# A change to a kernel

A Trainium2 kernel in Tile for eight cores. Each change is traced through the code before it is run; then its result is given, and at the end why.

## The inputs

The reference program's inputs, by name, type and shape, before any split over the cores:

~~~text
x: bfloat16 [128, 128, 256]
adj: bfloat16 [128, 128, 128]
L0_gnn_w_se: bfloat16 [3, 256]
L0_gnn_b_se: bfloat16 [3]
L0_gnn_conv1_w: bfloat16 [256, 256, 1]
L0_gnn_bn1_g: bfloat16 [256]
L0_gnn_bn1_b: bfloat16 [256]
L0_gnn_bn1_m: bfloat16 [256]
L0_gnn_bn1_v: bfloat16 [256]
L0_gnn_conv2_w: bfloat16 [256, 256, 17]
L0_gnn_bn2_g: bfloat16 [256]
L0_gnn_bn2_b: bfloat16 [256]
L0_gnn_bn2_m: bfloat16 [256]
L0_gnn_bn2_v: bfloat16 [256]
L0_gnn_w_msg: bfloat16 [256, 256]
L0_gnn_b_msg: bfloat16 [256]
L0_gnn_w_ih: bfloat16 [768, 512]
L0_gnn_b_ih: bfloat16 [768]
L0_gnn_w_hh: bfloat16 [768, 256]
L0_gnn_b_hh: bfloat16 [768]
L1_gnn_W1: bfloat16 [5, 256, 512]
L1_gnn_b1: bfloat16 [5, 512]
L1_gnn_W2: bfloat16 [5, 512, 256]
L1_gnn_b2: bfloat16 [5, 256]
L1_gnn_fusion_w: bfloat16 [5]
~~~

## The kernel

This version passes the check below. Parts that the changes do not touch are left out, as marked.

~~~python
import ml_dtypes
import numpy as np
from concourse import bass, mybir
from concourse.libnrt import PhysicalAddress, get_dma_mask_from_physical, logical_to_physical_core_id
BF = mybir.dt.bfloat16
F32 = mybir.dt.float32
ACT = mybir.ActivationFunctionType
ALU = mybir.AluOpType
AX = mybir.AxisListType
AXES = ("core_a", "core_b", "hbm")
GROUPS = [list(range(25)), [0, 1, 2, 3, 4, 5, 6, 7, 8], [0, 9, 10, 11, 12, 13, 14],
          [6, 7, 8, 12, 13, 14], [3, 4, 5, 9, 10, 11]]
RUNS = []
for _g in GROUPS:
    runs = []
    for i, v in enumerate(_g):
        if runs and runs[-1][0] + runs[-1][2] == v:
            runs[-1][2] += 1
        else:
            runs.append([v, i, 1])
    RUNS.append(runs)
NG = [len(g) for g in GROUPS]
OFF = [0, 128]
for _n in NG[1:]:
    OFF.append(OFF[-1] + 4 * _n)
NCOL = OFF[5]
NB = NCOL - 128
def input_shard_spec():
    return {"x": (AXES, None, None), "adj": (AXES, None, None),
            "L0_gnn_conv2_w": ("core_a", "core_b", None)}
def _consts():
    ident = np.eye(128, dtype=np.float32)
    mask = np.zeros((128, 5, 4, 32), np.float32)
    sel = np.zeros((128, 4, NB), np.float32)
    mem = np.zeros((128, 5, 128), np.float32)
    ind = np.zeros((128, NCOL), np.float32)
    eye25 = np.zeros((128, 32), np.float32)
    eye5 = np.zeros((128, 8), np.float32)
    for j in range(4):
        for n in range(25):
            eye25[32 * j + n, n] = 1
    for g, idx in enumerate(GROUPS):
        eye5[g, g] = 1
        for j in range(4):
            for n in idx:
                for m in idx:
                    mask[32 * j + n, g, j, m] = 1
                mem[g, g, 32 * j + n] = 1
            if g:
                for i, n in enumerate(idx):
                    sel[32 * j + n, g - 1, OFF[g] - 128 + j * NG[g] + i] = 1
        ind[g, OFF[g]:OFF[g + 1]] = 1
    parts = [("ident", ident), ("mask", mask.reshape(128, -1)), ("sel", sel.reshape(128, -1)),
             ("mem", mem.reshape(128, -1)), ("ind", ind), ("eye25", eye25), ("eye5", eye5)]
    offs, o = {}, 0
    for nme, a in parts:
        offs[nme] = (o, a.shape[1])
        o += a.shape[1]
    return np.concatenate([a for _, a in parts], 1).astype(ml_dtypes.bfloat16), offs
def kernel(tc, ins, outs):
    nc = tc.nc
    out = outs[0][:, :, :]
    ins = {k: v[(slice(None),) * len(v.shape)] for k, v in ins.items()}
    V, S, P, T = nc.vector, nc.scalar, nc.gpsimd, nc.tensor
    POOL = mybir.EngineType.Pool
    table, offs = _consts()
    tab = nc.inline_tensor(table, name="ktab")
    from contextlib import ExitStack
    with ExitStack() as st:
        cp = st.enter_context(tc.sbuf_pool(name="const", bufs=1))
        dp = st.enter_context(tc.tile_pool(name="dram", bufs=1, space=bass.MemoryType.DRAM))
        gm = dp.tile([8, 16, 128, 256], BF, name="gm")
        W = cp.tile([128, 8, 18, 128], BF, name="W")
        cc = st.enter_context(tc.collective(replica_groups=[list(range(8))],
                                            shared_outs=[gm[:, :, :, :], W[:]], sems=7))
        ct = cp.tile([128, table.shape[1]], BF, name="ct")
        om = cp.tile([128, 4, 4, 256], BF, name="om")
        hT = cp.tile([128, 2, 16, 128], BF, name="hT")
        nmpT = cp.tile([128, 2, 16, 128], BF, name="nmpT")
        hx = cp.tile([128, 2, 4, 16, 36], BF, name="hx")
        sgp = st.enter_context(tc.sbuf_pool(name="sig", bufs=2))
        ai = cp.tile([128, 4, 32], BF, name="ai")
        vec = cp.tile([64, 128], BF, name="vec")
        whT = cp.tile([128, 2, 768], BF, name="whT")
        wiT = cp.tile([128, 4, 768], BF, name="wiT")
        s1s = ExitStack()
        sg = s1s.enter_context(tc.sbuf_pool(name="stage", bufs=1))
        wk = s1s.enter_context(tc.sbuf_pool(name="work", bufs=2))
        ps = s1s.enter_context(tc.psum_pool(name="ps", bufs=8))
        def bank(dtype=F32):
            return ps.tile([128, 512 if dtype == F32 else 1024], dtype, name="bank", tag="bank")
        def cst(n):
            o, w = offs[n]
            return ct[:, o:o + w]
        adjs = sg.tile([128, 16, 128], BF, name="adjs")
        c2n = sg.tile([128, 128 * 17], BF, name="c2n")
        c1n = sg.tile([128, 2, 256], BF, name="c1n")
        wmn = sg.tile([128, 2, 256], BF, name="wmn")
        wsn = sg.tile([4, 256], BF, name="wsn")
        whn = sg.tile([128, 6, 256], BF, name="whn")
        win = sg.tile([128, 6, 512], BF, name="win")
        xr = ins["x"].rearrange("(g j) (q n) c -> j n g q c", j=4, q=4)
        def ldx(eng, g0, g1):
            for g, j in ((g, j) for g in range(g0, g1) for j in range(4)):
                eng.dma_start(out=om[32 * j:32 * j + 32, :, g], in_=xr[j, :, g])
        nc.sync.dma_start(out=ct[:, 0:128], in_=tab[:, 0:128])
        S.dma_start(out=c2n[:], in_=ins["L0_gnn_conv2_w"].rearrange("o c k -> o (c k)"))
        ldx(nc.sync, 0, 1)
        S.dma_start(out=c1n[:], in_=ins["L0_gnn_conv1_w"].rearrange("(t p) c k -> p t (c k)", p=128))
        S.dma_start(out=wmn[:], in_=ins["L0_gnn_w_msg"].rearrange("(t p) c -> p t c", p=128))
        ldx(nc.sync, 1, 2)
# ... lines 112 to 118 left out
        NV = r
# ... lines 120 to 124 left out
        P.dma_start(out=wsn[0:3, :], in_=ins["L0_gnn_w_se"][:, :])
        bmsg = cp.tile([1, 256], BF, name="bmsg")
        P.dma_start(out=bmsg[:], in_=ins["L0_gnn_b_msg"].unsqueeze(0))
        bse = cp.tile([128, 3], BF, name="bse")
        P.dma_start(out=bse[:], in_=ins["L0_gnn_b_se"].partition_broadcast(128))
        for n, k in vs2:
            ldv(n, k)
        fw = cp.tile([128, 5], BF, name="fw")
        P.dma_start(out=fw[:], in_=ins["L1_gnn_fusion_w"].partition_broadcast(128))
        b2 = cp.tile([5, 256], BF, name="b2")
        P.dma_start(out=b2[:], in_=ins["L1_gnn_b2"][:, :])
        S.dma_start(out=adjs[:], in_=ins["adj"].rearrange("b n m -> n b m"))
        ldx(nc.sync, 2, 4)
        nc.sync.dma_start(out=whn[:], in_=ins["L0_gnn_w_hh"].rearrange("(t p) c -> p t c", p=128))
        nc.sync.dma_start(out=win[:], in_=ins["L0_gnn_w_ih"].rearrange("(t p) c -> p t c", p=128))
        nc.sync.dma_start(out=ct[:, 128:], in_=tab[:, 128:])
        ident = cst("ident")
        ones = cp.tile([1, 128], BF, name="ones")
        mh = cp.tile([128, 8], F32, name="mh")
        LR = [(sg.tile([128, 4, 128], BF, name=f"Lt{i}"), sg.tile([128, 4, 128], BF, name=f"Rt{i}"))
              for i in range(2)]
        P.memset(mh[:], -0.5)
        P.memset(ones[:], 1.0)
        P.memset(hx[:, :, :, :, 0:2], 0.0)
        P.memset(hx[:, :, :, :, 34:36], 0.0)
        for Lt, Rt in LR:
            P.memset(Lt[:], 0.0)
            P.memset(Rt[:], 0.0)
            P.memset(Lt[:, :, 9:11], 1.0)
            P.memset(Rt[:, :, 11:13], 1.0)
        def rsq(dst, src, eps):
            if eps is not None:
                P.tensor_scalar(out=dst, in0=src, scalar1=eps, scalar2=None, op0=ALU.add)
            P.tensor_tensor(out=dst, in0=dst, in1=mh[:, 0:dst.shape[1]], op=ALU.pow)
        c2T = sg.tile([128, 18, 128], BF, name="c2T")
        c2v = c2n[:].rearrange("p (c k) -> p c k", k=17)
        for k0 in (0, 8, 16):
            kn = min(8, 17 - k0)
            b = bank(BF)
            for k in range(kn):
                T.transpose(b[:, k * 128:k * 128 + 128], c2v[:, :, k0 + k], ident)
            V.tensor_copy(c2T[:, k0:k0 + kn, :].rearrange("p a b -> p (a b)"), b[:, 0:kn * 128])
        Wl = sg.tile([128, 36, 128], BF, name="Wl")
        w01 = sg.tile([128, 9, 128], BF, name="w01")
        wsu = sg.tile([128, 3, 128], BF, name="wsu")
        wsu2 = sg.tile([128, 3, 128], BF, name="wsu2")
        taps = c2T[:].rearrange("p (j e) c -> p e j c", e=2)
        ev, od = taps[:, 0], taps[:, 1]
        def tt(o, a, b_, op, eng=V):
            eng.tensor_tensor(out=o, in0=a, in1=b_, op=op)
        def ts(o, a, s, eng=V):
            eng.tensor_scalar(out=o, in0=a, scalar1=s, scalar2=None, op0=ALU.mult)
        def wset(base, h, su, n):
            ts(Wl[:, base:base + n], h[:, 0:3 * n:3], 2.0)
            ts(Wl[:, base + 3:base + 3 + n], h[:, 2:3 * n:3], -2.0)
            tt(su[:, 0:n], h[:, 0:3 * n:3], h[:, 2:3 * n:3], ALU.add)
            tt(Wl[:, base + 6:base + 6 + n], su[:, 0:n], h[:, 1:3 * n:3], ALU.add)
            tt(Wl[:, base + 9:base + 9 + n], su[:, 0:n], h[:, 1:3 * n:3], ALU.subtract)
        tt(w01[:, 0:8], ev[:, 0:8], od[:, 0:8], ALU.add)
        V.tensor_copy(w01[:, 8], ev[:, 8])
        wset(0, ev, wsu, 3)
        wset(12, w01, wsu2, 3)
        wset(24, od, wsu, 2)
        ts(Wl[:, 26], od[:, 6], 2.0)
        ts(Wl[:, 29], od[:, 7], -2.0)
        tt(wsu2[:, 2], od[:, 6], od[:, 7], ALU.add)
        ts(Wl[:, 32], wsu2[:, 2], 2.0)
        P.memset(Wl[:, 35], 0.0)
        snd = sg.tile([128, 18, 128], BF, name="snd")
        pid = V.partition_id()
        V.tensor_copy(snd[:], Wl[:, bass.ds((pid % 2) * 18, 18), :])
        inc = cc.remote_dma_broadcast_einops(W[:].rearrange("p r m c -> p r (m c)"),
                                             snd[:].rearrange("p m c -> p (m c)"),
                                             remote_sem=cc.sems[0], repeat="R p f -> S p R f")
        cc.wait_inc(cc.sems[0], inc, acquire=[W[:]])
        def Wm(t, c, m):
            return W[:, t * 4 + c * 2 + m // 18, m % 18, :]
        c1T = cp.tile([128, 2, 256], BF, name="c1T")
        wmT = cp.tile([128, 2, 256], BF, name="wmT")
        wsT = cp.tile([128, 2, 4], BF, name="wsT")
        vt = cp.tile([128, NV], F32, name="vt")
# ... lines 206 to 219 left out
        def vcol(n, k):
            return vt[:, vrow[n]:vrow[n] + k]
        def bn(L):
            sc = cp.tile([128, 2], F32, name=L + "sc")
            bi = cp.tile([128, 2], F32, name=L + "bi")
            rsq(sc[:], vcol(L + "_v", 2), 1e-5)
            tt(sc[:], sc[:], vcol(L + "_g", 2), ALU.mult)
            tt(bi[:], sc[:], vcol(L + "_m", 2), ALU.mult)
            tt(bi[:], vcol(L + "_b", 2), bi[:], ALU.subtract)
            return sc, bi
        s1, bi1 = bn("L0_gnn_bn1")
        def stage1(g):
            bsl = slice(4 * g, 4 * g + 4)
            stt = wk.tile([128, 4, 6], F32, name="stt")
            mv = wk.tile([128, 4, 2], F32, name="mv")
            rs = wk.tile([128, 4], F32, name="rs")
            xn = wk.tile([128, 4, 256], BF, name="xn")
# ... lines 237 to 249 left out
            for c in range(2):
                S.activation(hT[:, c, bsl, :].rearrange("p j (q n) -> p q j n", q=4),
                             b[:, c * 512:c * 512 + 512].rearrange("p (q j n) -> p q j n", q=4, j=4), ACT.Relu)
            for t in range(2):
                b = bank()
                for c in range(2):
                    T.matmul(b[:], lhsT=c1T[:, c, t * 128:t * 128 + 128],
                             rhs=hT[:, c, bsl, :].rearrange("p j n -> p (j n)"), start=c == 0, stop=c == 1)
                S.activation(hx[:, t, :, bsl, 2:34].rearrange("p r j v -> p j v r"),
                             b[:].rearrange("p (j v r) -> p j v r", j=4, r=4), ACT.Relu,
                             bias=bi1[:, t:t + 1], scale=s1[:, t:t + 1])
            msg = wk.tile([128, 4, 256], BF, name="msg")
            for h in range(2):
                b = bank()
                for q in range(2):
                    j = 2 * h + q
                    for c in range(2):
                        T.matmul(b[:, q * 256:q * 256 + 256], lhsT=hT[:, c, 4 * g + j, :],
                                 rhs=wmT[:, c, :], start=c == 0, stop=False)
                    T.matmul(b[:, q * 256:q * 256 + 256], lhsT=ones[:], rhs=bmsg[:], start=False, stop=True)
                S.activation(msg[:, 2 * h:2 * h + 2, :], b[:].rearrange("p (j n) -> p j n", j=2), ACT.Relu)
            b = bank()
            for j in range(4):
                for c in range(2):
                    T.matmul(b[:, j * 4:j * 4 + 3], lhsT=hT[:, c, 4 * g + j, :],
                             rhs=wsT[:, c, 0:3], start=c == 0, stop=c == 1)
            Lt, Rt = LR[g % 2]
            sf = wk.tile([128, 4, 3], F32, name="sf")
            sq = wk.tile([128, 4, 3], F32, name="sq")
            nq = wk.tile([128, 4], F32, name="nq")
# ... lines 280 to 289 left out
            ts(Lt[:, :, 3:6], Rt[:, :, 0:3], 2.0)
            ts(Lt[:, :, 6:9], Rt[:, :, 3:6], 2.0)
            V.tensor_copy(Lt[:, :, 11:13], Rt[:, :, 9:11])
            b = bank(BF)
            for j in range(4):
                T.transpose(b[:, j * 128:j * 128 + 128], Lt[:, j, :], ident)
                T.transpose(b[:, 512 + j * 128:512 + j * 128 + 128], Rt[:, j, :], ident)
            LRT = wk.tile([128, 1024], BF, name="LRT")
            V.tensor_copy(LRT[:], b[:])
            bg = bank()
            for j in range(4):
                T.matmul(bg[:, j * 128:j * 128 + 128], lhsT=LRT[:, j * 128:j * 128 + 128],
                         rhs=LRT[:, 512 + j * 128:512 + j * 128 + 128], start=True, stop=True)
            E = wk.tile([128, 512], BF, name="E")
            S.activation(E[:], bg[:], ACT.Exp)
            ba = bank(BF)
            for j in range(4):
                T.transpose(ba[:, j * 128:j * 128 + 128], adjs[:, 4 * g + j, :], ident)
            AT = wk.tile([128, 512], BF, name="AT")
            tt(AT[:], E[:], ba[:, 0:512], ALU.mult)
            for t in range(2):
                b = bank()
                for j in range(4):
                    T.matmul(b[:, j * 128:j * 128 + 128], lhsT=msg[:, j, t * 128:t * 128 + 128],
                             rhs=AT[:, j * 128:j * 128 + 128], start=True, stop=True)
                S.activation(nmpT[:, t, bsl, :], b[:].rearrange("p (j n) -> p j n", j=4), ACT.Copy)
        for g in range(4):
            stage1(g)
        sig = {}
        def signals(q):
            sAC = sgp.tile([128, 2, 2, 2, 16, 12], BF, name="sAC")
            SGac = sgp.tile([128, 3, 2, 2, 2, 16, 11], BF, name="SGac")
            SGb = sgp.tile([128, 3, 2, 2, 16, 11], BF, name="SGb")
            sig[q] = (sAC, SGac, SGb)
            h = hx[:, :, :, :, 8 * q:8 * q + 12]
            we = 11 if q == 3 else 12
            if q == 3:
                P.memset(sAC[:, 1, :, 1, :, 11:12], 0.0)
            for par in range(2):
                tt(sAC[:, 0, :, par], h[:, :, 2 * par], h[:, :, 2 * par + 1], ALU.subtract)
            tt(sAC[:, 1, :, 0], h[:, :, 1], h[:, :, 2], ALU.subtract)
            tt(sAC[:, 1, :, 1, :, 0:we], h[:, :, 3, :, 0:we],
               hx[:, :, 0, :, 8 * q + 1:8 * q + 1 + we], ALU.subtract)
            a, an = slice(0, 11), slice(1, 12)
            for eng, e, o, dst in (
                    (V, sAC[:, :, :, 0].rearrange("p s c b v -> p (s c) b v"),
                     sAC[:, :, :, 1].rearrange("p s c b v -> p (s c) b v"),
                     [[SGac[:, k, :, :, par].rearrange("p s c b v -> p (s c) b v") for par in range(2)]
                      for k in range(3)]),
                    (P, h[:, :, 1], h[:, :, 3],
                     [[SGb[:, k, :, par] for par in range(2)] for k in range(3)])):
                tt(dst[0][0], e[:, :, :, a], e[:, :, :, an], ALU.subtract, eng)
                tt(dst[0][1], o[:, :, :, a], o[:, :, :, an], ALU.subtract, eng)
                tt(dst[1][1], o[:, :, :, a], e[:, :, :, an], ALU.add, eng)
                tt(dst[2][1], o[:, :, :, a], e[:, :, :, an], ALU.subtract, eng)
                tt(dst[1][0], e[:, :, :, a], o[:, :, :, a], ALU.add, eng)
                tt(dst[2][0], e[:, :, :, a], o[:, :, :, a], ALU.subtract, eng)
        signals(0)
        b = bank(BF)
        T.transpose(b[:, 0:NV - 8], vec[0:NV, :], ident[0:NV, 8:NV]) if False else \
            T.transpose(b[:, 0:NV], vec[0:NV, :], ident[0:NV, 0:NV])
        V.tensor_copy(vt[:, 8:NV], b[:, 8:NV])
        s2, bi2 = bn("L0_gnn_bn2")
        s2h = cp.tile([128, 2], F32, name="s2h")
        ts(s2h[:], s2[:], 0.5)
        brz = cp.tile([128, 4], F32, name="brz")
# ... lines 356 to 358 left out
        for c in range(2):
            b = bank(BF)
            for t in range(6):
                T.transpose(b[:, t * 128:t * 128 + 128], whn[:, t, c * 128:c * 128 + 128], ident)
            S.activation(whT[:, c, :], b[:, 0:768], ACT.Copy)
        for c in range(4):
            b = bank(BF)
            for t in range(6):
                T.transpose(b[:, t * 128:t * 128 + 128], win[:, t, c * 128:c * 128 + 128], ident)
            S.activation(wiT[:, c, :], b[:, 0:768], ACT.Copy)
        av = adjs[:].rearrange("p (g j) m -> p j g m", j=4)
        for j in range(4):
            P.tensor_copy(ai[32 * j:32 * j + 32], av[0:32, j, :, 0:32])
        tt(ai[:], ai[:], cst("eye25").unsqueeze(1).to_broadcast([128, 4, 32]), ALU.add, P)
        s1s.close()
        wk = st.enter_context(tc.sbuf_pool(name="work2", bufs=2, reuse_waits="tile"))
        l1p = st.enter_context(tc.sbuf_pool(name="l1", bufs=1, reuse_waits="tile"))
        ps = st.enter_context(tc.psum_pool(name="ps2", bufs=3, reuse_waits="tile"))
        w1 = l1p.tile([128, 5, 2, 512], BF, name="w1")
        w2 = l1p.tile([128, 5, 4, 256], BF, name="w2")
# ... lines 379 to 381 left out
        BDT = l1p.tile([128, 5, 4, 128], BF, name="BDT")
        T0 = l1p.tile([128, 4, 128], BF, name="T0")
        TB = l1p.tile([128, 4, 4, 128], BF, name="TB")
        def mbank(tag, dtype=F32):
            return ps.tile([128, 512 if dtype == F32 else 1024], dtype, name=tag, tag=tag,
                           bufs=2 if tag == "ms" else 3)
        xcs = {}
        def conv(q, t):
            if t == 0:
                xcs[q] = wk.tile([128, 2, 512], BF, name="xc")
            banks = []
            for si, base in (("A", 0), ("B", 12), ("C", 24)):
                b = mbank("cv")
                banks.append(b)
                def mov(kind, off, c):
                    sAC, SGac, SGb = sig[q]
                    par, v = off & 1, off >> 1
                    if kind == "s":
                        return sAC[:, 1, c, par, :, v:v + 8]
                    k = "USD".index(kind)
                    if si == "B":
                        return SGb[:, k, c, par, :, v:v + 8]
                    return SGac[:, k, 0 if si == "A" else 1, c, par, :, v:v + 8]
# ... lines 405 to 420 left out
            A, B, C = banks
            PQ = wk.tile([128, 2, 4, 128], F32, name="PQ", bufs=1)
            R = wk.tile([128, 2, 2, 128], F32, name="R", bufs=1)
            z = wk.tile([128, 4, 128], F32, name="z", bufs=1)
            tmp = wk.tile([128, 512], F32, name="ctmp", bufs=1)
            Bs = wk.tile([128, 512], F32, name="Bs", bufs=1)
# ... lines 427 to 438 left out
        def gru(q, t):
            qs = slice(32 * q, 32 * q + 32)
            if t == 0:
                oTs[q] = wk.tile([128, 2, 512], BF, name="oT")
            xc, oT = xcs[q], oTs[q]
            gi = [xc[:, 0], xc[:, 1], nmpT[:, 0, :, qs], nmpT[:, 1, :, qs]]
            gh = [hT[:, 0, :, qs], hT[:, 1, :, qs]]
            def mm(parts, blk):
                b = mbank("gr")
                lst = []
# ... lines 449 to 455 left out
            rr = wk.tile([128, 512], BF, name="rr", bufs=1)
            zz = wk.tile([128, 512], BF, name="zz", bufs=1)
            tq = wk.tile([128, 512], F32, name="tq", bufs=1)
            nn = wk.tile([128, 512], BF, name="nn", bufs=1)
            dd = wk.tile([128, 512], BF, name="dd", bufs=1)
# ... lines 461 to 474 left out
        xm = l1p.tile([128, 4, 256], F32, name="xm")
        def outp(q):
            oT = oTs[q]
            b = mbank("ms", BF)
            for g in range(4):
                for t in range(2):
                    T.transpose(b[:, g * 256 + t * 128:g * 256 + t * 128 + 128],
                                oT[:, t, g * 128:g * 128 + 128], ident)
            bv = b[:].rearrange("p (g c) -> p g c", g=4)
            tt(xm[:] if q == 0 else om[:, q], om[:, q], bv, ALU.add)
        mk = cst("mask").rearrange("p (g j m) -> p g j m", g=5, j=4)
        sel = cst("sel").rearrange("p (g c) -> p g c", g=4)
        mem = cst("mem").rearrange("p (g c) -> p g c", g=5)
        wf = l1p.tile([128, 5], F32, name="wf")
        b2w = l1p.tile([5, 256], BF, name="b2w")
        def prep0():
            wmax = l1p.tile([128, 1], F32, name="wmax")
            wsum = l1p.tile([128, 1], F32, name="wsum")
# ... lines 493 to 497 left out
            wd = l1p.tile([5, 5], F32, name="wd")
            wc = l1p.tile([5, 1], F32, name="wc")
            tt(wd[:], wf[0:5, :], cst("eye5")[0:5, 0:5], ALU.mult)
            V.tensor_reduce(out=wc[:], in_=wd[:], axis=AX.X, op=ALU.add)
            ts(b2w[:], b2[:], wc[:])
        def prep(q):
            bd = l1p.tile([128, 5, 4, 32], F32, name="bd")
            bdb = l1p.tile([128, 5, 128], BF, name="bdb")
            dg = l1p.tile([128, 5], F32, name="dg", bufs=2)
            iz = l1p.tile([128, 5], F32, name="iz", bufs=2)
            tt(bd[:], mk, ai[:, q, :].unsqueeze(1).unsqueeze(1).to_broadcast([128, 5, 4, 32]), ALU.mult, P)
            V.tensor_reduce(out=dg[:], in_=bd[:], axis=AX.XY, op=ALU.add)
            V.tensor_scalar(out=iz[:], in0=dg[:], scalar1=0.0, scalar2=None, op0=ALU.is_equal)
            tt(dg[:], dg[:], iz[:], ALU.add)
            rsq(dg[:], dg[:], None)
            tt(dg[:], dg[:], iz[:], ALU.subtract)
            dgb = dg[:].unsqueeze(2).to_broadcast([128, 5, 128])
            tt(bdb[:], bd[:].rearrange("p g j m -> p g (j m)"), dgb, ALU.mult, P)
            b = mbank("ms", BF)
            for g in range(5):
                T.transpose(b[:, g * 128:g * 128 + 128], bdb[:, g, :], ident)
            tt(BDT[:, :, q, :], b[:, 0:640].rearrange("p (g n) -> p g n", g=5), dgb, ALU.mult)
            ts(T0[:, q], BDT[:, 0, q, :], wf[:, 0:1], P)
            b = mbank("ms")
            for g in range(1, 5):
                T.matmul(b[0:NB, (g - 1) * 128:g * 128], lhsT=sel[:, g - 1, :], rhs=BDT[:, g, q, :],
                         start=True, stop=True)
            tt(TB[0:NB, q], b[0:NB, :].rearrange("p (g n) -> p g n", g=4),
               wf[0:NB, 1:5].unsqueeze(2).to_broadcast([NB, 4, 128]), ALU.mult)
        GO = [0]
        for n in [32] + NG[1:]:
            GO.append(GO[-1] + 16 * n)
        xa = l1p.tile([128, 2, GO[5]], BF, name="xa")
        h1 = l1p.tile([128, 4, GO[5]], BF, name="h1")
        SA = l1p.tile([128, 4, 256], BF, name="SA")
        SB = l1p.tile([128, 4, 256], BF, name="SB")
        sbt = l1p.tile([128, 2, 4, NB], BF, name="sbt")
        h2 = l1p.tile([128, 4, 256], BF, name="h2")
        NW = [32] + NG[1:]
        def l1_ln():
            stt = l1p.tile([128, 4, 6], F32, name="stt1")
            mv = l1p.tile([128, 4, 2], F32, name="mv1")
            rs = l1p.tile([128, 4], F32, name="rs1")
            nm = l1p.tile([128, 4], F32, name="nm1")
# ... lines 542 to 565 left out
        def l1_h1(e):
            b = mbank("ms")
            b_ = mbank("ms")
            for g in range(5):
                d = b[:] if g == 0 else b_[:, GO[g] - 512:GO[g + 1] - 512]
                for c in range(2):
                    T.matmul(d, lhsT=w1[:, g, c, e * 128:e * 128 + 128], rhs=xa[:, c, GO[g]:GO[g + 1]],
                             start=c == 0, stop=c == 1)
                S.activation(h1[:, e, GO[g]:GO[g + 1]], d, ACT.Relu, bias=vt[:, b1c + g * 4 + e:b1c + g * 4 + e + 1])
        def l1_sa(h):
            b = mbank("ms")
            for k in range(2):
                q = 2 * h + k
                for e in range(4):
                    T.matmul(b[:, k * 256:k * 256 + 256], lhsT=h1[:, e, q * 128:q * 128 + 128], rhs=w2[:, 0, e, :],
                             start=e == 0, stop=e == 3)
            S.activation(SA[:, 2 * h:2 * h + 2], b[:].rearrange("p (k c) -> p k c", k=2), ACT.Copy)
        def l1_sb(t):
            b = mbank("ms")
            for g in range(1, 5):
                for e in range(4):
                    T.matmul(b[:, GO[g] - 512:GO[g + 1] - 512], lhsT=w2[:, g, e, t * 128:t * 128 + 128],
                             rhs=h1[:, e, GO[g]:GO[g + 1]], start=e == 0, stop=e == 3)
            for g in range(1, 5):
                S.activation(sbt[:, t, :, OFF[g] - 128:OFF[g + 1] - 128],
                             b[:, GO[g] - 512:GO[g + 1] - 512].rearrange("p (q n) -> p q n", q=4), ACT.Copy)
# ... lines 592 to 597 left out
        def l1_agg(q):
            for g0, g1 in ((0, 2), (2, 4), (4, 5)):
                b = mbank("ms")
                for g in range(g0, g1):
                    d = b[:, (g - g0) * 256:(g - g0) * 256 + 256]
                    if g == 0:
                        T.matmul(d, lhsT=T0[:, q, :], rhs=SA[:, q], start=True, stop=False)
                    else:
                        T.matmul(d, lhsT=TB[0:NB, q, g - 1, :], rhs=SB[0:NB, q], start=True, stop=False)
                    T.matmul(d, lhsT=mem[0:5, g, :], rhs=b2w[:], start=False, stop=True)
                    V.scalar_tensor_tensor(out=om[:, 0, q, :] if g == 4 else xm[:, q], in0=d, scalar=0.0,
                                           in1=xm[:, q], op0=ALU.max, op1=ALU.add)
        gmv = gm[:, :, :, :].rearrange("r (g j) (q n) c -> r q j n g c", j=4, q=4)
        def to_root(i, pieces, first=False):
            for arm in tc.SwitchCoreId([POOL]):
                rank = arm.logical % 8
                if rank == 0:
                    if first:
                        cc.wait_entry_barrier(synchronizes=[gm[:, :, :, :]])
                    continue
                root = logical_to_physical_core_id(arm.logical - rank, arm.node_id_4)
                pa = PhysicalAddress.from_phys(root, node_id=arm.node_id_4)
                for (q, g0, g1) in pieces:
                    cc.remote_dma(gmv[rank, q, :, :, g0:g1, :], om[:, q, g0:g1, :], remote_sem=cc.sems[i],
                                  pid=pa.pnc, routing_id=pa.rid,
                                  dma_engine_mask=get_dma_mask_from_physical(arm.pa.phys, root))
        ov = out.rearrange("(r b) n c -> r b n c", r=8)
        ovj = out.rearrange("(r g j) (q n) c -> r q j n g c", r=8, j=4, q=4)
        def own(q, g0, g1):
            for j in range(4):
                nc.sync.dma_start(out=ovj[0, q, j, :, g0:g1], in_=om[32 * j:32 * j + 32, q, g0:g1, :])
        def collect(i, q, g0, g1):
            bs, ns = slice(4 * g0, 4 * g1), slice(32 * q, 32 * q + 32)
            for arm in tc.SwitchCoreId([POOL, mybir.EngineType.SP]):
                if arm.logical % 8:
                    continue
                ne = sum(bin(get_dma_mask_from_physical(
                    logical_to_physical_core_id(arm.logical + r, arm.node_id_4), arm.pa.phys)).count("1")
                    for r in range(1, 8))
                cc.wait_inc(cc.sems[i], ne, acquire=[gm[:, bs, ns, :]])
                nc.sync.dma_start(out=ov[1:8, bs, ns, :], in_=gm[1:8, bs, ns, :])
        prep0()
        conv(0, 0)
        signals(1)
        prep(0)
        conv(0, 1)
        prep(1)
        signals(2)
        conv(1, 0)
        gru(0, 0)
        prep(2)
        conv(1, 1)
        gru(0, 1)
        outp(0)
        prep(3)
        l1_ln()
        signals(3)
        conv(2, 0)
        for q in range(4):
            l1_xa(q)
        gru(1, 0)
        l1_h1(0)
        l1_h1(1)
        conv(2, 1)
        l1_h1(2)
        l1_h1(3)
        gru(1, 1)
        outp(1)
        l1_sa(0)
        l1_sa(1)
        l1_sb(0)
        l1_sb(1)
        to_root(1, [(1, 0, 4)], first=True)
        own(1, 0, 4)
        conv(3, 0)
        l1_sbt()
        gru(2, 0)
        l1_agg(0)
        l1_agg(1)
        conv(3, 1)
        l1_agg(2)
        l1_agg(3)
        gru(2, 1)
        outp(2)
        to_root(2, [(0, 0, 4)])
        own(0, 0, 4)
        to_root(3, [(2, 0, 4)])
        own(2, 0, 4)
        collect(1, 1, 0, 4)
        gru(3, 0)
        gru(3, 1)
        outp(3)
        to_root(4, [(3, 0, 4)])
        own(3, 0, 4)
        collect(2, 0, 0, 4)
        collect(3, 2, 0, 4)
        collect(4, 3, 0, 4)
~~~

## The check

Each version is built for the chip and then run in the instruction-level simulator with its race detector on. The run must end, and the outputs must be finite and agree with the reference within bounds. A version can fail by a data race, a semaphore race, a deadlock, NaN or inf, wrong values, a read of memory that it has not written, or a refusal by the build. The simulator fills memory that was never written with NaN and refuses most reads of bytes that still belong to an earlier tile. Tile gives a tile its slot at its first write; tiles of one tag take their slots in the order in which the code first writes them, while other ready work may be reordered; a deadlock over slots is found when the kernel is built.

## Change 1, to the kernel above

~~~diff
--- before.py
+++ after.py
@@ -30,28 +30,28 @@
             "L0_gnn_conv2_w": ("core_a", "core_b", None)}
 def _consts():
     ident = np.eye(128, dtype=np.float32)
-    mask = np.zeros((128, 5, 4, 32), np.float32)
+    mask = np.zeros((128, 5, 32), np.float32)
+    jmask = np.zeros((128, 4, 32), np.float32)
     sel = np.zeros((128, 4, NB), np.float32)
     mem = np.zeros((128, 5, 128), np.float32)
-    ind = np.zeros((128, NCOL), np.float32)
     eye25 = np.zeros((128, 32), np.float32)
     eye5 = np.zeros((128, 8), np.float32)
     for j in range(4):
         for n in range(25):
             eye25[32 * j + n, n] = 1
+        jmask[32 * j:32 * j + 32, j] = 1
     for g, idx in enumerate(GROUPS):
         eye5[g, g] = 1
         for j in range(4):
             for n in idx:
                 for m in idx:
-                    mask[32 * j + n, g, j, m] = 1
+                    mask[32 * j + n, g, m] = 1
                 mem[g, g, 32 * j + n] = 1
             if g:
                 for i, n in enumerate(idx):
                     sel[32 * j + n, g - 1, OFF[g] - 128 + j * NG[g] + i] = 1
-        ind[g, OFF[g]:OFF[g + 1]] = 1
-    parts = [("ident", ident), ("mask", mask.reshape(128, -1)), ("sel", sel.reshape(128, -1)),
-             ("mem", mem.reshape(128, -1)), ("ind", ind), ("eye25", eye25), ("eye5", eye5)]
+    parts = [("ident", ident), ("mask", mask.reshape(128, -1)), ("jmask", jmask.reshape(128, -1)), ("sel", sel.reshape(128, -1)),
+             ("mem", mem.reshape(128, -1)), ("eye25", eye25), ("eye5", eye5)]
     offs, o = {}, 0
     for nme, a in parts:
         offs[nme] = (o, a.shape[1])
@@ -104,11 +104,11 @@
             for g, j in ((g, j) for g in range(g0, g1) for j in range(4)):
                 eng.dma_start(out=om[32 * j:32 * j + 32, :, g], in_=xr[j, :, g])
         nc.sync.dma_start(out=ct[:, 0:128], in_=tab[:, 0:128])
-        S.dma_start(out=c2n[:], in_=ins["L0_gnn_conv2_w"].rearrange("o c k -> o (c k)"))
         ldx(nc.sync, 0, 1)
         S.dma_start(out=c1n[:], in_=ins["L0_gnn_conv1_w"].rearrange("(t p) c k -> p t (c k)", p=128))
+        S.dma_start(out=c2n[:], in_=ins["L0_gnn_conv2_w"].rearrange("o c k -> o (c k)"))
         S.dma_start(out=wmn[:], in_=ins["L0_gnn_w_msg"].rearrange("(t p) c -> p t c", p=128))
-        ldx(nc.sync, 1, 2)
+        ldx(nc.sync, 1, 4)
         vs = [("L0_gnn_bn1_v", 2), ("L0_gnn_bn1_g", 2), ("L0_gnn_bn1_b", 2), ("L0_gnn_bn1_m", 2)]
         vs2 = [("L0_gnn_bn2_g", 2), ("L0_gnn_bn2_b", 2), ("L0_gnn_bn2_m", 2), ("L0_gnn_bn2_v", 2),
                ("L0_gnn_b_ih", 6), ("L0_gnn_b_hh", 6), ("L1_gnn_b1", 20)]
@@ -133,72 +133,70 @@
         P.dma_start(out=fw[:], in_=ins["L1_gnn_fusion_w"].partition_broadcast(128))
         b2 = cp.tile([5, 256], BF, name="b2")
         P.dma_start(out=b2[:], in_=ins["L1_gnn_b2"][:, :])
-        S.dma_start(out=adjs[:], in_=ins["adj"].rearrange("b n m -> n b m"))
-        ldx(nc.sync, 2, 4)
+        nc.sync.dma_start(out=adjs[:], in_=ins["adj"].rearrange("b n m -> n b m"))
         nc.sync.dma_start(out=whn[:], in_=ins["L0_gnn_w_hh"].rearrange("(t p) c -> p t c", p=128))
         nc.sync.dma_start(out=win[:], in_=ins["L0_gnn_w_ih"].rearrange("(t p) c -> p t c", p=128))
         nc.sync.dma_start(out=ct[:, 128:], in_=tab[:, 128:])
         ident = cst("ident")
         ones = cp.tile([1, 128], BF, name="ones")
-        mh = cp.tile([128, 8], F32, name="mh")
-        LR = [(sg.tile([128, 4, 128], BF, name=f"Lt{i}"), sg.tile([128, 4, 128], BF, name=f"Rt{i}"))
-              for i in range(2)]
+        mh = cp.tile([128, 20], F32, name="mh")
+        LR = [sg.tile([128, 2, 4, 32], BF, name=f"LR{i}") for i in range(2)]
         P.memset(mh[:], -0.5)
         P.memset(ones[:], 1.0)
         P.memset(hx[:, :, :, :, 0:2], 0.0)
         P.memset(hx[:, :, :, :, 34:36], 0.0)
-        for Lt, Rt in LR:
-            P.memset(Lt[:], 0.0)
-            P.memset(Rt[:], 0.0)
-            P.memset(Lt[:, :, 9:11], 1.0)
-            P.memset(Rt[:, :, 11:13], 1.0)
+        for L_ in LR:
+            P.memset(L_[:], 0.0)
+            P.memset(L_[:, 0, :, 9:11], 1.0)
+            P.memset(L_[:, 1, :, 11:13], 1.0)
         def rsq(dst, src, eps):
             if eps is not None:
                 P.tensor_scalar(out=dst, in0=src, scalar1=eps, scalar2=None, op0=ALU.add)
             P.tensor_tensor(out=dst, in0=dst, in1=mh[:, 0:dst.shape[1]], op=ALU.pow)
+        def tt(o, a, b_, op, eng=V):
+            eng.tensor_tensor(out=o, in0=a, in1=b_, op=op)
+        def ts(o, a, s, eng=V):
+            eng.tensor_scalar(out=o, in0=a, scalar1=s, scalar2=None, op0=ALU.mult)
         c2T = sg.tile([128, 18, 128], BF, name="c2T")
-        c2v = c2n[:].rearrange("p (c k) -> p c k", k=17)
-        for k0 in (0, 8, 16):
-            kn = min(8, 17 - k0)
-            b = bank(BF)
-            for k in range(kn):
-                T.transpose(b[:, k * 128:k * 128 + 128], c2v[:, :, k0 + k], ident)
-            V.tensor_copy(c2T[:, k0:k0 + kn, :].rearrange("p a b -> p (a b)"), b[:, 0:kn * 128])
         Wl = sg.tile([128, 36, 128], BF, name="Wl")
         w01 = sg.tile([128, 9, 128], BF, name="w01")
         wsu = sg.tile([128, 3, 128], BF, name="wsu")
         wsu2 = sg.tile([128, 3, 128], BF, name="wsu2")
-        taps = c2T[:].rearrange("p (j e) c -> p e j c", e=2)
-        ev, od = taps[:, 0], taps[:, 1]
-        def tt(o, a, b_, op, eng=V):
-            eng.tensor_tensor(out=o, in0=a, in1=b_, op=op)
-        def ts(o, a, s, eng=V):
-            eng.tensor_scalar(out=o, in0=a, scalar1=s, scalar2=None, op0=ALU.mult)
-        def wset(base, h, su, n):
-            ts(Wl[:, base:base + n], h[:, 0:3 * n:3], 2.0)
-            ts(Wl[:, base + 3:base + 3 + n], h[:, 2:3 * n:3], -2.0)
-            tt(su[:, 0:n], h[:, 0:3 * n:3], h[:, 2:3 * n:3], ALU.add)
-            tt(Wl[:, base + 6:base + 6 + n], su[:, 0:n], h[:, 1:3 * n:3], ALU.add)
-            tt(Wl[:, base + 9:base + 9 + n], su[:, 0:n], h[:, 1:3 * n:3], ALU.subtract)
-        tt(w01[:, 0:8], ev[:, 0:8], od[:, 0:8], ALU.add)
-        V.tensor_copy(w01[:, 8], ev[:, 8])
-        wset(0, ev, wsu, 3)
-        wset(12, w01, wsu2, 3)
-        wset(24, od, wsu, 2)
-        ts(Wl[:, 26], od[:, 6], 2.0)
-        ts(Wl[:, 29], od[:, 7], -2.0)
-        tt(wsu2[:, 2], od[:, 6], od[:, 7], ALU.add)
-        ts(Wl[:, 32], wsu2[:, 2], 2.0)
-        P.memset(Wl[:, 35], 0.0)
         snd = sg.tile([128, 18, 128], BF, name="snd")
         pid = V.partition_id()
-        V.tensor_copy(snd[:], Wl[:, bass.ds((pid % 2) * 18, 18), :])
-        inc = cc.remote_dma_broadcast_einops(W[:].rearrange("p r m c -> p r (m c)"),
-                                             snd[:].rearrange("p m c -> p (m c)"),
-                                             remote_sem=cc.sems[0], repeat="R p f -> S p R f")
-        cc.wait_inc(cc.sems[0], inc, acquire=[W[:]])
         def Wm(t, c, m):
             return W[:, t * 4 + c * 2 + m // 18, m % 18, :]
+        def weights():
+            c2v = c2n[:].rearrange("p (c k) -> p c k", k=17)
+            for k0 in (0, 8, 16):
+                kn = min(8, 17 - k0)
+                b = bank(BF)
+                for k in range(kn):
+                    T.transpose(b[:, k * 128:k * 128 + 128], c2v[:, :, k0 + k], ident)
+                V.tensor_copy(c2T[:, k0:k0 + kn, :].rearrange("p a b -> p (a b)"), b[:, 0:kn * 128])
+            taps = c2T[:].rearrange("p (j e) c -> p e j c", e=2)
+            ev, od = taps[:, 0], taps[:, 1]
+            def wset(base, h, su, n):
+                S.activation(Wl[:, base:base + n], h[:, 0:3 * n:3], ACT.Copy, scale=2.0)
+                S.activation(Wl[:, base + 3:base + 3 + n], h[:, 2:3 * n:3], ACT.Copy, scale=-2.0)
+                tt(su[:, 0:n], h[:, 0:3 * n:3], h[:, 2:3 * n:3], ALU.add)
+                tt(Wl[:, base + 6:base + 6 + n], su[:, 0:n], h[:, 1:3 * n:3], ALU.add)
+                tt(Wl[:, base + 9:base + 9 + n], su[:, 0:n], h[:, 1:3 * n:3], ALU.subtract)
+            tt(w01[:, 0:8], ev[:, 0:8], od[:, 0:8], ALU.add)
+            V.tensor_copy(w01[:, 8], ev[:, 8])
+            wset(0, ev, wsu, 3)
+            wset(12, w01, wsu2, 3)
+            wset(24, od, wsu, 2)
+            S.activation(Wl[:, 26], od[:, 6], ACT.Copy, scale=2.0)
+            S.activation(Wl[:, 29], od[:, 7], ACT.Copy, scale=-2.0)
+            tt(wsu2[:, 2], od[:, 6], od[:, 7], ALU.add)
+            S.activation(Wl[:, 32], wsu2[:, 2], ACT.Copy, scale=2.0)
+            P.memset(Wl[:, 35], 0.0)
+            V.tensor_copy(snd[:], Wl[:, bass.ds((pid % 2) * 18, 18), :])
+            inc = cc.remote_dma_broadcast_einops(W[:].rearrange("p r m c -> p r (m c)"),
+                                                 snd[:].rearrange("p m c -> p (m c)"),
+                                                 remote_sem=cc.sems[0], repeat="R p f -> S p R f")
+            cc.wait_inc(cc.sems[0], inc, acquire=[W[:]])
         c1T = cp.tile([128, 2, 256], BF, name="c1T")
         wmT = cp.tile([128, 2, 256], BF, name="wmT")
         wsT = cp.tile([128, 2, 4], BF, name="wsT")
@@ -228,7 +226,8 @@
             tt(bi[:], vcol(L + "_b", 2), bi[:], ALU.subtract)
             return sc, bi
         s1, bi1 = bn("L0_gnn_bn1")
-        def stage1(g):
+        st_ = [dict() for _ in range(4)]
+        def stA(g):
             bsl = slice(4 * g, 4 * g + 4)
             stt = wk.tile([128, 4, 6], F32, name="stt")
             mv = wk.tile([128, 4, 2], F32, name="mv")
@@ -250,30 +249,15 @@
             for c in range(2):
                 S.activation(hT[:, c, bsl, :].rearrange("p j (q n) -> p q j n", q=4),
                              b[:, c * 512:c * 512 + 512].rearrange("p (q j n) -> p q j n", q=4, j=4), ACT.Relu)
-            for t in range(2):
-                b = bank()
-                for c in range(2):
-                    T.matmul(b[:], lhsT=c1T[:, c, t * 128:t * 128 + 128],
-                             rhs=hT[:, c, bsl, :].rearrange("p j n -> p (j n)"), start=c == 0, stop=c == 1)
-                S.activation(hx[:, t, :, bsl, 2:34].rearrange("p r j v -> p j v r"),
-                             b[:].rearrange("p (j v r) -> p j v r", j=4, r=4), ACT.Relu,
-                             bias=bi1[:, t:t + 1], scale=s1[:, t:t + 1])
-            msg = wk.tile([128, 4, 256], BF, name="msg")
-            for h in range(2):
-                b = bank()
-                for q in range(2):
-                    j = 2 * h + q
-                    for c in range(2):
-                        T.matmul(b[:, q * 256:q * 256 + 256], lhsT=hT[:, c, 4 * g + j, :],
-                                 rhs=wmT[:, c, :], start=c == 0, stop=False)
-                    T.matmul(b[:, q * 256:q * 256 + 256], lhsT=ones[:], rhs=bmsg[:], start=False, stop=True)
-                S.activation(msg[:, 2 * h:2 * h + 2, :], b[:].rearrange("p (j n) -> p j n", j=2), ACT.Relu)
+        def stB(g):
+            bsl = slice(4 * g, 4 * g + 4)
             b = bank()
             for j in range(4):
                 for c in range(2):
                     T.matmul(b[:, j * 4:j * 4 + 3], lhsT=hT[:, c, 4 * g + j, :],
                              rhs=wsT[:, c, 0:3], start=c == 0, stop=c == 1)
-            Lt, Rt = LR[g % 2]
+            L_ = LR[g % 2]
+            Lt, Rt = L_[:, 0], L_[:, 1]
             sf = wk.tile([128, 4, 3], F32, name="sf")
             sq = wk.tile([128, 4, 3], F32, name="sq")
             nq = wk.tile([128, 4], F32, name="nq")
@@ -290,31 +274,53 @@
             ts(Lt[:, :, 3:6], Rt[:, :, 0:3], 2.0)
             ts(Lt[:, :, 6:9], Rt[:, :, 3:6], 2.0)
             V.tensor_copy(Lt[:, :, 11:13], Rt[:, :, 9:11])
+            for t in range(2):
+                b = bank()
+                for c in range(2):
+                    T.matmul(b[:], lhsT=c1T[:, c, t * 128:t * 128 + 128],
+                             rhs=hT[:, c, bsl, :].rearrange("p j n -> p (j n)"), start=c == 0, stop=c == 1)
+                S.activation(hx[:, t, :, bsl, 2:34].rearrange("p r j v -> p j v r"),
+                             b[:].rearrange("p (j v r) -> p j v r", j=4, r=4), ACT.Relu,
+                             bias=bi1[:, t:t + 1], scale=s1[:, t:t + 1])
+            msg = wk.tile([128, 4, 256], BF, name="msg", bufs=3)
+            st_[g]["msg"] = msg
+            for h in range(2):
+                b = bank()
+                for q in range(2):
+                    j = 2 * h + q
+                    for c in range(2):
+                        T.matmul(b[:, q * 256:q * 256 + 256], lhsT=hT[:, c, 4 * g + j, :],
+                                 rhs=wmT[:, c, :], start=c == 0, stop=False)
+                    T.matmul(b[:, q * 256:q * 256 + 256], lhsT=ones[:], rhs=bmsg[:], start=False, stop=True)
+                S.activation(msg[:, 2 * h:2 * h + 2, :], b[:].rearrange("p (j n) -> p j n", j=2), ACT.Relu)
+        def stC(g):
+            L_ = LR[g % 2]
             b = bank(BF)
-            for j in range(4):
-                T.transpose(b[:, j * 128:j * 128 + 128], Lt[:, j, :], ident)
-                T.transpose(b[:, 512 + j * 128:512 + j * 128 + 128], Rt[:, j, :], ident)
-            LRT = wk.tile([128, 1024], BF, name="LRT")
-            V.tensor_copy(LRT[:], b[:])
-            bg = bank()
-            for j in range(4):
-                T.matmul(bg[:, j * 128:j * 128 + 128], lhsT=LRT[:, j * 128:j * 128 + 128],
-                         rhs=LRT[:, 512 + j * 128:512 + j * 128 + 128], start=True, stop=True)
-            E = wk.tile([128, 512], BF, name="E")
-            S.activation(E[:], bg[:], ACT.Exp)
+            for k in range(2):
+                T.transpose(b[:, k * 128:k * 128 + 128], L_[:, k].rearrange("p j k -> p (j k)"), ident)
+            LRT = wk.tile([128, 256], BF, name="LRT")
+            V.tensor_copy(LRT[:], b[:, 0:256])
             ba = bank(BF)
             for j in range(4):
                 T.transpose(ba[:, j * 128:j * 128 + 128], adjs[:, 4 * g + j, :], ident)
+            bg = bank()
+            for j in range(4):
+                T.matmul(bg[:, j * 128:j * 128 + 128], lhsT=LRT[32 * j:32 * j + 32, 0:128],
+                         rhs=LRT[32 * j:32 * j + 32, 128:256], start=True, stop=True)
+            E = wk.tile([128, 512], BF, name="E")
+            S.activation(E[:], bg[:], ACT.Exp)
             AT = wk.tile([128, 512], BF, name="AT")
+            st_[g]["AT"] = AT
             tt(AT[:], E[:], ba[:, 0:512], ALU.mult)
+        def stD(g):
+            bsl = slice(4 * g, 4 * g + 4)
+            msg, AT = st_[g]["msg"], st_[g]["AT"]
             for t in range(2):
                 b = bank()
                 for j in range(4):
                     T.matmul(b[:, j * 128:j * 128 + 128], lhsT=msg[:, j, t * 128:t * 128 + 128],
                              rhs=AT[:, j * 128:j * 128 + 128], start=True, stop=True)
                 S.activation(nmpT[:, t, bsl, :], b[:].rearrange("p (j n) -> p j n", j=4), ACT.Copy)
-        for g in range(4):
-            stage1(g)
         sig = {}
         def signals(q):
             sAC = sgp.tile([128, 2, 2, 2, 16, 12], BF, name="sAC")
@@ -344,10 +350,37 @@
                 tt(dst[2][1], o[:, :, :, a], e[:, :, :, an], ALU.subtract, eng)
                 tt(dst[1][0], e[:, :, :, a], o[:, :, :, a], ALU.add, eng)
                 tt(dst[2][0], e[:, :, :, a], o[:, :, :, a], ALU.subtract, eng)
+        def gw(wT, src, c):
+            b = bank(BF)
+            for t in range(6):
+                T.transpose(b[:, t * 128:t * 128 + 128], src[:, t, c * 128:c * 128 + 128], ident)
+            S.activation(wT[:, c, :], b[:, 0:768], ACT.Copy)
+        stA(0)
+        weights()
+        stA(1)
+        stB(0)
+        stA(2)
+        stB(1)
+        stC(0)
+        stA(3)
+        stB(2)
+        stC(1)
+        stD(0)
+        stB(3)
         signals(0)
+        gw(whT, whn, 0)
+        gw(whT, whn, 1)
+        stC(2)
+        stD(1)
+        gw(wiT, win, 0)
+        gw(wiT, win, 1)
+        stC(3)
+        stD(2)
+        gw(wiT, win, 2)
+        gw(wiT, win, 3)
+        stD(3)
         b = bank(BF)
-        T.transpose(b[:, 0:NV - 8], vec[0:NV, :], ident[0:NV, 8:NV]) if False else \
-            T.transpose(b[:, 0:NV], vec[0:NV, :], ident[0:NV, 0:NV])
+        T.transpose(b[:, 0:NV], vec[0:NV, :], ident[0:NV, 0:NV])
         V.tensor_copy(vt[:, 8:NV], b[:, 8:NV])
         s2, bi2 = bn("L0_gnn_bn2")
         s2h = cp.tile([128, 2], F32, name="s2h")
@@ -356,20 +389,24 @@
         tt(brz[:], vcol("L0_gnn_b_ih", 4), vcol("L0_gnn_b_hh", 4), ALU.add)
         bin_ = vt[:, vrow["L0_gnn_b_ih"] + 4:vrow["L0_gnn_b_ih"] + 6]
         bhn = vt[:, vrow["L0_gnn_b_hh"] + 4:vrow["L0_gnn_b_hh"] + 6]
-        for c in range(2):
-            b = bank(BF)
-            for t in range(6):
-                T.transpose(b[:, t * 128:t * 128 + 128], whn[:, t, c * 128:c * 128 + 128], ident)
-            S.activation(whT[:, c, :], b[:, 0:768], ACT.Copy)
-        for c in range(4):
-            b = bank(BF)
-            for t in range(6):
-                T.transpose(b[:, t * 128:t * 128 + 128], win[:, t, c * 128:c * 128 + 128], ident)
-            S.activation(wiT[:, c, :], b[:, 0:768], ACT.Copy)
         av = adjs[:].rearrange("p (g j) m -> p j g m", j=4)
         for j in range(4):
             P.tensor_copy(ai[32 * j:32 * j + 32], av[0:32, j, :, 0:32])
         tt(ai[:], ai[:], cst("eye25").unsqueeze(1).to_broadcast([128, 4, 32]), ALU.add, P)
+        ma = sg.tile([128, 4, 5, 32], F32, name="ma")
+        iz = sg.tile([128, 4, 5], F32, name="iz")
+        dg = cp.tile([128, 4, 5], F32, name="dg")
+        mab = cp.tile([128, 4, 5, 32], BF, name="mab")
+        for q in range(4):
+            tt(ma[:, q], cst("mask").rearrange("p (g m) -> p g m", g=5),
+               ai[:, q].unsqueeze(1).to_broadcast([128, 5, 32]), ALU.mult, P)
+        V.tensor_reduce(out=dg[:], in_=ma[:], axis=AX.X, op=ALU.add)
+        V.tensor_scalar(out=iz[:], in0=dg[:], scalar1=0.0, scalar2=None, op0=ALU.is_equal)
+        tt(dg[:], dg[:], iz[:], ALU.add)
+        P.tensor_tensor(out=dg[:].rearrange("p a b -> p (a b)"), in0=dg[:].rearrange("p a b -> p (a b)"),
+                        in1=mh[:], op=ALU.pow)
+        tt(dg[:], dg[:], iz[:], ALU.subtract, P)
+        tt(mab[:], ma[:], dg[:].unsqueeze(3).to_broadcast([128, 4, 5, 32]), ALU.mult, P)
         s1s.close()
         wk = st.enter_context(tc.sbuf_pool(name="work2", bufs=2, reuse_waits="tile"))
         l1p = st.enter_context(tc.sbuf_pool(name="l1", bufs=1, reuse_waits="tile"))
@@ -390,7 +427,7 @@
             if t == 0:
                 xcs[q] = wk.tile([128, 2, 512], BF, name="xc")
             banks = []
-            for si, base in (("A", 0), ("B", 12), ("C", 24)):
+            for si, base in (("B", 12), ("A", 0), ("C", 24)):
                 b = mbank("cv")
                 banks.append(b)
                 def mov(kind, off, c):
@@ -418,7 +455,7 @@
                             T.matmul(b[:, pr * 128:pr * 128 + 128], lhsT=Wm(t, c, m), rhs=mov(kd, off, c),
                                      start=i == 0, stop=i == n - 1)
                             i += 1
-            A, B, C = banks
+            B, A, C = banks
             PQ = wk.tile([128, 2, 4, 128], F32, name="PQ", bufs=1)
             R = wk.tile([128, 2, 2, 128], F32, name="R", bufs=1)
             z = wk.tile([128, 4, 128], F32, name="z", bufs=1)
@@ -482,7 +519,6 @@
                                 oT[:, t, g * 128:g * 128 + 128], ident)
             bv = b[:].rearrange("p (g c) -> p g c", g=4)
             tt(xm[:] if q == 0 else om[:, q], om[:, q], bv, ALU.add)
-        mk = cst("mask").rearrange("p (g j m) -> p g j m", g=5, j=4)
         sel = cst("sel").rearrange("p (g c) -> p g c", g=4)
         mem = cst("mem").rearrange("p (g c) -> p g c", g=5)
         wf = l1p.tile([128, 5], F32, name="wf")
@@ -500,23 +536,16 @@
             tt(wd[:], wf[0:5, :], cst("eye5")[0:5, 0:5], ALU.mult)
             V.tensor_reduce(out=wc[:], in_=wd[:], axis=AX.X, op=ALU.add)
             ts(b2w[:], b2[:], wc[:])
-        def prep(q):
-            bd = l1p.tile([128, 5, 4, 32], F32, name="bd")
-            bdb = l1p.tile([128, 5, 128], BF, name="bdb")
-            dg = l1p.tile([128, 5], F32, name="dg", bufs=2)
-            iz = l1p.tile([128, 5], F32, name="iz", bufs=2)
-            tt(bd[:], mk, ai[:, q, :].unsqueeze(1).unsqueeze(1).to_broadcast([128, 5, 4, 32]), ALU.mult, P)
-            V.tensor_reduce(out=dg[:], in_=bd[:], axis=AX.XY, op=ALU.add)
-            V.tensor_scalar(out=iz[:], in0=dg[:], scalar1=0.0, scalar2=None, op0=ALU.is_equal)
-            tt(dg[:], dg[:], iz[:], ALU.add)
-            rsq(dg[:], dg[:], None)
-            tt(dg[:], dg[:], iz[:], ALU.subtract)
-            dgb = dg[:].unsqueeze(2).to_broadcast([128, 5, 128])
-            tt(bdb[:], bd[:].rearrange("p g j m -> p g (j m)"), dgb, ALU.mult, P)
+        def prep_t(q):
+            bdb = l1p.tile([128, 5, 4, 32], BF, name="bdb", bufs=2)
+            tt(bdb[:], mab[:, q].unsqueeze(2).to_broadcast([128, 5, 4, 32]),
+               cst("jmask").rearrange("p (j m) -> p j m", j=4).unsqueeze(1).to_broadcast([128, 5, 4, 32]), ALU.mult)
             b = mbank("ms", BF)
             for g in range(5):
-                T.transpose(b[:, g * 128:g * 128 + 128], bdb[:, g, :], ident)
-            tt(BDT[:, :, q, :], b[:, 0:640].rearrange("p (g n) -> p g n", g=5), dgb, ALU.mult)
+                T.transpose(b[:, g * 128:g * 128 + 128], bdb[:, g].rearrange("p j m -> p (j m)"), ident)
+            tt(BDT[:, :, q, :], b[:, 0:640].rearrange("p (g n) -> p g n", g=5),
+               dg[:, q].unsqueeze(2).to_broadcast([128, 5, 128]), ALU.mult)
+        def prep_s(q):
             ts(T0[:, q], BDT[:, 0, q, :], wf[:, 0:1], P)
             b = mbank("ms")
             for g in range(1, 5):
@@ -639,56 +668,58 @@
         prep0()
         conv(0, 0)
         signals(1)
-        prep(0)
         conv(0, 1)
-        prep(1)
-        signals(2)
+        prep_t(0)
+        prep_t(1)
         conv(1, 0)
         gru(0, 0)
-        prep(2)
+        signals(2)
+        prep_t(2)
+        prep_t(3)
         conv(1, 1)
         gru(0, 1)
+        conv(2, 0)
         outp(0)
-        prep(3)
         l1_ln()
         signals(3)
-        conv(2, 0)
+        for q in range(4):
+            prep_s(q)
+        gru(1, 0)
         for q in range(4):
             l1_xa(q)
-        gru(1, 0)
+        conv(2, 1)
         l1_h1(0)
         l1_h1(1)
-        conv(2, 1)
+        gru(1, 1)
         l1_h1(2)
         l1_h1(3)
-        gru(1, 1)
+        conv(3, 0)
         outp(1)
+        to_root(1, [(1, 0, 4)], first=True)
+        own(1, 0, 4)
         l1_sa(0)
         l1_sa(1)
+        gru(2, 0)
         l1_sb(0)
         l1_sb(1)
-        to_root(1, [(1, 0, 4)], first=True)
-        own(1, 0, 4)
-        conv(3, 0)
+        conv(3, 1)
         l1_sbt()
-        gru(2, 0)
         l1_agg(0)
         l1_agg(1)
-        conv(3, 1)
+        gru(2, 1)
         l1_agg(2)
         l1_agg(3)
-        gru(2, 1)
-        outp(2)
         to_root(2, [(0, 0, 4)])
         own(0, 0, 4)
+        collect(1, 1, 0, 4)
+        gru(3, 0)
+        outp(2)
         to_root(3, [(2, 0, 4)])
         own(2, 0, 4)
-        collect(1, 1, 0, 4)
-        gru(3, 0)
+        collect(2, 0, 0, 4)
         gru(3, 1)
         outp(3)
         to_root(4, [(3, 0, 4)])
         own(3, 0, 4)
-        collect(2, 0, 0, 4)
         collect(3, 2, 0, 4)
         collect(4, 3, 0, 4)
~~~

### Trace

**Step 1. Inventory, in diff order.**
- `_consts`: `mask` shrinks to [128,5,32], `jmask` [128,4,32] is added, `ind` goes.
- Loads: `c2n` follows `c1n`; `ldx(nc.sync, 1, 4)` merges two calls; `adjs` moves to the sync queue.
- `mh` widens to 20. Four `Lt`/`Rt` tiles become two `LR` tiles of [128,2,4,32].
- Weight work moves into `weights()`; the ×2 and ×-2 go to ScalarE.
- `stage1` splits into `stA`..`stD`. `msg` gets `bufs=3`, `LRT` becomes [128,256], and the `bg` matmuls take 32-row operands.
- `gw` replaces the two GRU weight loops; stages interleave.
- `ma`, `iz`, `dg`, `mab` are computed before `s1s.close()`; `prep` splits into `prep_t` and `prep_s`.
- `conv` visits B, A, C. The final schedule is reordered, including `to_root`, `own` and `collect`.

**Step 2. Constants and loads.** Does every `cst` name still exist? `ident`, `mask`, `jmask`, `sel`, `mem`, `eye25` and `eye5` are in `parts`; no printed line reads `ind`. `ident` still occupies columns 0:128, matching the first table load. For old `bd` at partition 32*1+3, only j=1 was nonzero. `jmask[32 * j:32 * j + 32, j] = 1` selects that same block, so `mask * jmask` equals the old mask. `ldx` g=1,2,3 fills the same `om` slices once each. The meaning is preserved.

**Step 3. LR layout.** Who writes columns 13..31, now transposed and multiplied? `P.memset(L_[:], 0.0)` covers them, then columns 9:11 of side 0 and 11:13 of side 1 become 1. `stB` writes 3:6, 6:9 and 11:13 in printed lines; lines 280 to 289 of the old stage are left out. `"p j k -> p (j k)"` is 4*32=128 columns, so after the transpose graph j's features occupy partitions 32j..32j+31. `LRT[:]` copies 256 written columns. For j=0, rows 0:32; for j=2, rows 64:96; for j=3, rows 96:128. The finite product equals the older 128-row product, since the dropped rows were zero.

**Step 4. Four row groups into one bank.** The lines are:
`bg = bank()` and, for j in 0..3, `T.matmul(bg[:, j * 128:j * 128 + 128], lhsT=LRT[32 * j:32 * j + 32, 0:128], rhs=LRT[32 * j:32 * j + 32, 128:256], start=True, stop=True)`.
`bg` is [128,512] F32, 2048 bytes, exactly one bank. The outputs occupy bytes 0..511, 512..1023, 1024..1535 and 1536..2047, on all 128 partitions. Thus every write touches all four quadrants of the same bank.
The row positions are 0, 32, 64, 96. The Trainium skill's tensor-engine page says operands at distinct 32-row starts land in distinct row groups, and such matmuls run concurrently with starts about 4 ns apart. Does disjoint-column output protect them? The Trainium skill's PSUM page says different row tiles cannot access one bank at the same time, and software must synchronize them; measured collisions include TensorE-against-TensorE writes at one bank and quadrant.
What orders j=0 before j=1? Both are on TensorE, and between them no other engine reads `bg`. The only reader is `S.activation(E[:], bg[:], ACT.Exp)` after j=3. Tile supplies queue order between two TensorE writes, which does not suffice across row tiles. Program-order completion does not separate their streams in time. In the old code each operand was `LRT[:, ...]`, all 128 rows, so the four matmuls shared one full tile. This is an unordered same-bank access for every g, 0 through 3.

**Step 5. Other TensorE writes.** Do changed neighbours introduce the same pattern? `ones` and `mem[0:5]` matmuls start at row 0, overlapping the row groups of their full-row companions, rather than disjoint row tiles. `prep_t` transposes 128 rows. `gw` uses 128 rows. Only `bg` has disjoint row groups. Accumulation bits do not matter there: each `bg` write starts and stops alone.

**Step 6. Stage slots.** Can `msg` deadlock? First writes are `stB(0)`, `stB(1)`, `stB(2)`: three slots. `stD(0)` precedes `stB(3)`, freeing slot 0. For `AT`, two slots serve `stC(0)` and `stC(1)`; `stD(0)` precedes `stC(2)`, and `stD(1)` precedes `stC(3)`. `LR[0]` is read by `stC(0)` before `stB(2)` rewrites it; `LR[1]` by `stC(1)` before `stB(3)`. The slot order closes. Hidden `stA` internals are partly left out.

**Step 7. Weight exchange.** `c2T`, `Wl` and `snd` are written within `weights()` before the broadcast, and `Wl[:, 35]` is still set by memset. `S.activation(... ACT.Copy, scale=2.0)` has legal SBUF operands. `cc.wait_inc(cc.sems[0], inc, acquire=[W[:]])` still follows the send, and `conv(0, 0)` comes later. Each core sends before waiting, so no send depends on its own wait.

**Step 8. Degree work.** Are all `dg` bytes set? `q` 0..3 fills `ma`, and the reduction leaves F32 [128,4,5]. Padding partitions give 0, `iz`=1, sum 1, power 1, minus 1 = 0, hence finite. `mh` has exactly 4*5=20 columns. `ma` and `iz` have their last readers before `s1s.close()`, and the later pools carry `reuse_waits="tile"`. `dg` and `mab` live in `cp`. Added bytes: `mab` 1280, `dg` 80, `ma` 2560, `iz` 80, `msg` 2048. The `LR` and `LRT` cuts give back 3072 each.

**Step 9. Final order.** `xc`: `gru(0, 1)` precedes `conv(2, 0)`, and `gru(1, 1)` precedes `conv(3, 0)`. `oT`: `outp(0)` precedes `gru(2, 0)`; `outp(1)` precedes `gru(3, 0)`. `sig`: `conv(0, 1)` precedes `signals(2)` and `conv(1, 1)` precedes `signals(3)`. `B, A, C = banks` matches the append order. `prep_s` precedes `l1_agg`; all four `l1_agg` calls precede `to_root(2, ...)`. `collect(2, ...)` at the root follows sends that need nothing later from it.

**Step 10. Weighing.** Steps 2, 3 and 6 to 9 leave values, slots and semaphores consistent. Step 4 leaves four concurrent row-tile writes in one bank with no wait, first met in `stC(0)`. The expectation is a PSUM bank conflict reported as a race; the remaining doubt is whether the simulator's detector distinguishes row tiles on one engine.

Verdict before the run: it fails with a data race (chance of passing: 30 in 100).

### Result

The version failed with a data race.

~~~text
concourse.bass_interp.WorkerRaceCondition: Worker process crashed during simulation: 1 (exit code 1), 2 (exit code 1), 3 (exit code 1), 4 (exit code 1), 5 (exit code 1), 6 (exit code 1), 7 (exit code 1), 8 (exit code 1)
Worker 1 raised bass_rust.PsumBankConflict: PSUM bank conflict (core 0): PE WRITE(bank_469) and the earlier PE WRITE(bank_469) both use PSUM bank 1, partitions 0-31, and nothing orders them: the earlier instruction is PE instruction #214 and engine PE is only synchronized with PE instructions through #204. PSUM collision: two Tensor Engine matmuls from different row tiles (stationary operands at SBUF partitions 0 and 32, tiling mode 32x128) write the same PSUM bank quadrant (partitions 0-127 and 0-127) without ordering. The PE array runs different row tiles of one tiling mode concurrently; on  [cut]
Prior Instruction I-470 :  PE Matmult wait:S[Activation_88]>=19 out=[dt.float32@bank_469_set:[[512, 128], [1, 128]]] in=[dt.bfloat16@LRT_462_set+128:[[256, 32], [1, 128]], dt.bfloat16@LRT_462_set:[[256, 32], [1, 128]]] start_tensor_calc=True stop_tensor_calc=True tile_size=(32, 128) tile_position=(0, 0) ldweights=False  layer=timed_kernel
Current Instruction I-471 :  PE Matmult out=[dt.float32@bank_469_set+128:[[512, 128], [1, 128]]] in=[dt.bfloat16@LRT_462_set+8320:[[256, 32], [1, 128]], dt.bfloat16@LRT_462_set+8192:[[256, 32], [1, 128]]] start_tensor_calc=True stop_tensor_calc=True tile_size=(32, 128) tile_position=(32, 0) ldweights=False  layer=timed_kernel
Prior Instruction Traceback:
File "kernel.py", line 364, in kernel
stC(0)
File "kernel.py", line 308, in stC
T.matmul(bg[:, j * 128:j * 128 + 128], lhsT=LRT[32 * j:32 * j + 32, 0:128],
~~~

## Trying a fix

Step 4 found it. I-470 at tile_position (0, 0) and I-471 at (32, 0) are the j=0 and j=1 matmuls of stC(0) into bank_469; PE is synchronized only through #204, the earlier write is #214. The message is cut. Each row tile needs its own bank.

~~~diff
--- before.py
+++ after.py
@@ -304,10 +304,10 @@
             for j in range(4):
                 T.transpose(ba[:, j * 128:j * 128 + 128], adjs[:, 4 * g + j, :], ident)
-            bg = bank()
+            E = wk.tile([128, 512], BF, name="E")
             for j in range(4):
-                T.matmul(bg[:, j * 128:j * 128 + 128], lhsT=LRT[32 * j:32 * j + 32, 0:128],
+                bg = bank()
+                T.matmul(bg[:, 0:128], lhsT=LRT[32 * j:32 * j + 32, 0:128],
                          rhs=LRT[32 * j:32 * j + 32, 128:256], start=True, stop=True)
-            E = wk.tile([128, 512], BF, name="E")
-            S.activation(E[:], bg[:], ACT.Exp)
+                S.activation(E[:, j * 128:j * 128 + 128], bg[:, 0:128], ACT.Exp)
             AT = wk.tile([128, 512], BF, name="AT")
             st_[g]["AT"] = AT
~~~

The four row tiles of a stage now write four live PSUM tiles, hence four banks, and a reused bank waits for its Exp reader. With `ba` held, five of eight slots are needed, or six with `b`, so no slot cycle arises. `E` still gets all 512 columns. SBUF totals stay the same. The doubt left is a second fault in the reordered stages or sends that the early stop in stC(0) hid. Chance of passing: 82 in 100.

The patched version passed the check.

The run confirms that one bank for each row tile ends the conflict and that the reordered stages and sends pass the check; the patched version was not run on a chip. The patch cures the fault and leaves the 32-row operands and the independence of the four matmuls in place. It gives up the single `Exp` over 512 columns for four over 128, and a stage takes three more PSUM slots. No other printed place needs mending.

## Why change 1 failed

The rule stands in the message and in the Trainium skill's PSUM page: different row tiles may not access one bank at the same time, and issue order on TensorE does not separate them. In the passing kernel the same loop read all 128 rows of `LRT`, so its four matmuls shared one full tile. A chip can raise an error here too: that page measured error 1004 at 4 or more fp32 columns.

The trace in hindsight. The forecast of the trace was right. Steps 4 and 10 decided it, and both hold: queue order does not suffice across row tiles, and `stC(0)` meets the pattern first.

The first result settles step 10's doubt "whether the simulator's detector distinguishes row tiles on one engine": it does. The pass of the patched version bears out the slots, the degree work and the final order of steps 6, 8 and 9 as well. Step 3 leaned on left-out lines of the old stage, step 6 on the partly hidden `stA`, and step 9 on the partly hidden `conv` and `gru`. The race does not depend on them.

To carry over. When a change narrows matmul operands so that they fall into different row tiles of one tiling mode, check that their outputs do not share a PSUM bank in the same 32-partition quadrant unless a wait or an explicit drain orders the one write after the other; disjoint columns and issue order on TensorE do not protect them.
